# A change to a kernel

A Trainium2 kernel in Tile. Each change is traced through the code before it is run; then its result is given, and at the end why.

## The inputs

From the reference program:

~~~python
kernel_name = 'mk_perceiver_d2_seqx_r4_c8f04e'
~~~

The reference program's inputs, by name, type and shape:

~~~text
x: float32 [2, 256, 256]
ctx_1024: float32 [2, 4096, 256]
mask_1x1xSxS2_ik0: int32 [1, 1, 256, 4096]
L0_attn_W_DQ: float32 [256, 32]
L0_attn_b_DQ: float32 [32]
L0_attn_W_UQ: float32 [32, 1024]
L0_attn_b_UQ: float32 [1024]
L0_attn_W_DKV: float32 [256, 32]
L0_attn_b_DKV: float32 [32]
L0_attn_W_UK: float32 [32, 1024]
L0_attn_b_UK: float32 [1024]
L0_attn_W_UV: float32 [32, 1024]
L0_attn_b_UV: float32 [1024]
L0_attn_W_QR: float32 [32, 256]
L0_attn_b_QR: float32 [256]
L0_attn_W_KR: float32 [256, 32]
L0_attn_b_KR: float32 [32]
L0_attn_W_O: float32 [1024, 256]
L0_attn_b_O: float32 [256]
L0_ffn_gate_w: float32 [8, 256]
L0_ffn_we_gate: float32 [8, 256, 688]
L0_ffn_we_up: float32 [8, 256, 688]
L0_ffn_we_down: float32 [8, 688, 256]
L0_ffn_sw_gate: float32 [256, 688]
L0_ffn_sw_up: float32 [256, 688]
L0_ffn_sw_down: float32 [688, 256]
L1_xattn_w_out: float32 [256, 256]
L1_xattn_b_out: float32 [256]
L1_attn_Wq: float32 [256, 256]
L1_attn_bq: float32 [256]
L1_attn_Wk: float32 [256, 256]
L1_attn_bk: float32 [256]
L1_attn_Wv: float32 [256, 256]
L1_attn_bv: float32 [256]
L1_ffn_sim_matrix: float32 [256, 16]
L1_ffn_gates: float32 [16]
L1_ffn_q_proj: float32 [16, 256, 64]
L1_ffn_k_proj: float32 [16, 256, 64]
L1_ffn_v_proj: float32 [16, 256, 64]
L1_ffn_o_proj: float32 [16, 64, 256]
~~~

## The kernel

This version passes the check below. Parts that the changes do not touch are left out, as marked.

~~~python
import math
from contextlib import ExitStack
import concourse.bass as bass
import concourse.tile as tile
from concourse import mybir
from concourse.masks import make_identity
from concourse._compat import with_exitstack
F32 = mybir.dt.float32
BF16 = mybir.dt.bfloat16
I32 = mybir.dt.int32
AF = mybir.ActivationFunctionType
ALU = mybir.AluOpType
AX = mybir.AxisListType
PSUM = bass.MemoryType.PSUM
P = 128
B, S, D = 2, 256, 256
NT = 4
S2 = 4096
NKC = S2 // P
NEG = -1e20
@with_exitstack
def tile_perceiver(ctx: ExitStack, tc: tile.TileContext, t):
    nc = tc.nc
    def pool(es, name, bufs, space=None):
        kw = {} if space is None else {"space": space}
        return es.enter_context(tc.tile_pool(name=name, bufs=bufs, **kw))
# ... lines 27 to 30 left out
    def evac(out, in_):
        turn[0] ^= 1
        if turn[0]:
            nc.vector.tensor_copy(out, in_)
        else:
            nc.scalar.copy(out, in_)
    def bcast(ap, n):
        return ap.unsqueeze(len(ap.shape)).to_broadcast(list(ap.shape) + [n])
    x = cst.tile([P, NT, D], F32, name="x")
    xn = cst.tile([P, NT, D], F32, name="xn")
    xnT = cst.tile([P, 2, NT * P], F32, name="xnT")
    nc.sync.dma_start(x, t["x"].rearrange("b (q p) d -> p (b q) d", p=P))
    V = big.tile([P, B * NKC, 16 * 17 + 16], F32, name="V")
# ... lines 44 to 47 left out
    ident = cst.tile([P, P], F32, name="ident")
    make_identity(nc, ident)
    identb = cst.tile([P, P], BF16, name="identb")
    nc.vector.tensor_copy(identb, ident)
    eps = cst.tile([P, 1], F32, name="eps")
    nc.gpsimd.memset(eps, 1e-5)
    ones = cst.tile([P, P], F32, name="ones")
    nc.gpsimd.memset(ones, 1.0)
    upper = cst.tile([P, P], F32, name="upper")
# ... lines 57 to 60 left out
    falling = cst.tile([P, 16], F32, name="falling")
    nc.gpsimd.iota(falling, pattern=[[-1, 16]], base=16, channel_multiplier=0, allow_small_or_imprecise_dtypes=True)
    stack = cst.tile([P, 32], F32, name="stack")
    for g in range(4):
        nc.gpsimd.tensor_copy(stack[32 * g : 32 * g + 32, :], ident[32 * g : 32 * g + 32, 32 * g : 32 * g + 32])
    mvc = cst.tile([P, NT, 2], F32, name="mvc")
    mvd = cst.tile([P, NT, 2], F32, name="mvd")
    gw = cst.tile([P, 2, 8], F32, name="gw")
    ready = cst.tile([P, 1], F32, name="ready")
    def get_ready(func):
        tc.keep_in_program_order(nc.scalar.activation(ready, eps, func))
    def layernorm_stats(mv, sm, tt):
        st = sm.tile([P, 6], F32, name="st", bufs=2)
        nc.vector.bn_stats(st, x[:, tt, :])
        nc.vector.bn_aggr(mv[:, tt, :], st)
    def layernorm_T(es, tag, scale_rows=None, mv=None, then=None, between=None, turn=None):
        sm = pool(es, f"ln_{tag}", 1)
        pt, name = turn or (pool(es, f"lnp_{tag}", 2, PSUM), "ps_t")
        if mv is None:
            mv = sm.tile([P, NT, 2], F32, name="mv")
            for tt in range(NT):
                layernorm_stats(mv, sm, tt)
        rstd = sm.tile([P, NT], F32, name="rstd")
# ... lines 84 to 101 left out
    def transpose_tokens(pt, dst, src, name="ps_t"):
        for k in range(2):
            ps = pt.tile([P, NT * P], F32, name=name)
            for tt in range(NT):
                nc.tensor.transpose(
                    ps[:, tt * P : (tt + 1) * P], src[:, tt, k * P : (k + 1) * P], ident
                )
            evac(dst[:, k, :], ps)
    def chosen_two(sm, vals, n, tag, far):
        rank = falling[:, 0:n].unsqueeze(1).to_broadcast([P, NT, n])
        top = sm.tile([P, NT], F32, name=f"top{tag}")
        both = sm.tile([P, 2, NT, n], F32, name=f"sel{tag}")
        sel = [both[:, i] for i in range(2)]
        rest = sm.tile([P, NT, n], F32, name=f"rest{tag}")
        for i, v in enumerate((vals, rest)):
            s = sel[i]
            nc.vector.reduce_max(top, v, axis=AX.X)
            nc.vector.tensor_tensor(s, v, bcast(top, n), ALU.is_equal)
            nc.vector.tensor_tensor(s, s, rank, ALU.mult)
            nc.vector.reduce_max(top, s, axis=AX.X)
            nc.vector.tensor_tensor(s, s, bcast(top, n), ALU.is_equal)
            if i == 0:
                nc.vector.scalar_tensor_tensor(rest, s, -far, vals, op0=ALU.mult, op1=ALU.add)
        return both
    maskN = big.tile([P, 2, S2], BF16, name="maskN")
    maskA = big.tile([P, 8, S], BF16, name="maskA")
    maskM = big.tile([P, 24, S], I32, name="maskM")
    anyq = big.tile([P, 2], F32, name="anyq")
    anyb = big.tile([P, S], BF16, name="anyb")
    def step_tiles(s):
        return (2 - 2 * (s % 2), 3 - 2 * (s % 2)), s // 2
    added_tiles = sorted(step_tiles(s)[0][0] * 8 + 2 * step_tiles(s)[1] for s in (1, 3, 5, 7))
    by_vector = [step_tiles(6)[0][0] * 8 + 2 * step_tiles(6)[1]]
    ADDED = {kt: 2 * n for n, kt in enumerate(added_tiles)}
    KEPT = {kt: 2 * n for n, kt in enumerate(k for k in range(0, NKC, 2) if k not in ADDED)}
    TILES, ALWAYS = 15, 9
    dr = pool(ctx, "dram", 1, bass.MemoryType.DRAM)
    xnd = dr.tile([NT * P, D], F32, name="xnd")
    eod = dr.tile([TILES * P, D], F32, name="eod")
    onesd = dr.tile([8, P], F32, name="onesd")
    zerosd = dr.tile([4, 64], F32, name="zerosd")
    maxd = dr.tile([32, S], F32, name="maxd")
    nc.scalar.dma_start(onesd, ones[0:8, :])
    pad = cst.tile([P, 2, 32], F32, name="pad")
    nc.vector.memset(pad, 0.0)
    nc.scalar.dma_start(zerosd, pad[0:4].rearrange("p a b -> p (a b)"))
    mla = ExitStack()
    wm = pool(mla, "mla_w", 1)
    with ExitStack() as es:
# ... lines 151 to 153 left out
        FB = 1024
        def load_ctx(e, fb):
            ct = ctp.tile([P, 2, FB], F32, name="ct")
# ... lines 157 to 160 left out
            cn = ctp.tile([P, FB // P, D], F32, name="cn")
# ... lines 162 to 173 left out
        pa = pool(es, "pacc", 2, PSUM)
        w1 = wm.tile([P, 2, 2, 97], F32, name="w1")
        nc.vector.memset(w1, 0.0)
        b1 = wm.tile([97, 2], F32, name="b1")
        nc.vector.memset(b1, 0.0)
        for j, at, n in ((0, 0, "DQ"), (0, 64, "DQ"), (1, 0, "DKV"), (1, 64, "KR")):
# ... lines 180 to 186 left out
        wO = wt.tile([P, 8, D], F32, name="wO")
        nc.gpsimd.dma_start(wO, t["L0_attn_W_O"].rearrange("(h p) c -> p h c", p=P))
        wup = wt.tile([33, 3, 1024], F32, name="wup")
# ... lines 190 to 192 left out
        wqr = wt.tile([33, 256], F32, name="wqr")
        nc.gpsimd.dma_start(wqr[0:32, :], t["L0_attn_W_QR"])
        nc.gpsimd.dma_start(wqr[32:33, :], t["L0_attn_b_QR"].unsqueeze(0))
        up = wt.tile([P, 3, 8, 64], F32, name="up")
# ... lines 197 to 201 left out
        M = wm.tile([96, 8, 64], F32, name="M")
        nc.vector.memset(M, 0.0)
        N4 = wm.tile([P, 2, D], F32, name="N4")
        bO = wm.tile([P, D], F32, name="bO")
        nc.gpsimd.dma_start(bO, t["L0_attn_b_O"].partition_broadcast(P))
        with nc.allow_non_contiguous_dma(reason="small"):
            nc.gpsimd.dma_start(gw, t["gate_wT"].rearrange("(k p) e -> p k e", p=P))
        def factor(j):
            pv = pp.tile([P, 2, D], F32, name="ph").rearrange("p a b -> p (a b)").rearrange("p (h c) -> p h c", c=64)
            for h in range(8):
                nc.tensor.transpose(pv[:, h, 0:33], wup[:, j, h * P : (h + 1) * P], ident[0:33, 0:33])
            nc.scalar.copy(up[:, j, :, 0:33], pv[:, :, 0:33])
        def mla_weights():
            for j in range(1, 3):
                factor(j)
            pm = pp.tile([P, 2, D], F32, name="ph")
# ... lines 218 to 229 left out
            pn = pp.tile([P, 2, D], F32, name="ph")
# ... lines 231 to 237 left out
        def mla_bias():
            pb = pp.tile([P, 2, D], F32, name="ph")
# ... lines 240 to 245 left out
            rows = ctp.tile([P, 2, FB], F32, name="ct")[:, 0, 0:D]
            nc.scalar.copy(rows, pb[:, 0, :])
            pb = pp.tile([P, 2, D], F32, name="ph")
            nc.tensor.matmul(pb[:, 0, :], lhsT=ones, rhs=rows, start=True, stop=True)
            nc.vector.tensor_add(bO, pb[:, 0, :], bO)
        anyp = mp.tile([P, 2, 8], F32, name="anyp")
        def mask_part(i, pp):
            if i < 16:
                qb, c = i // 8, i % 8
                mi = mp.tile([P, 512], I32, name="mi", bufs=2)
                nc.scalar.dma_start(mi, t["mask"][0, 0, qb * P : (qb + 1) * P, c * 512 : (c + 1) * 512])
                dst = maskN[:, qb, c * 512 : (c + 1) * 512]
                nc.vector.tensor_scalar(dst, mi, 0.0, NEG, op0=ALU.is_equal, op1=ALU.mult)
                nc.vector.reduce_max(anyp[:, qb, c : c + 1], dst, axis=AX.X)
            elif i == 16:
                nc.vector.reduce_max(anyq, anyp, axis=AX.X)
                nc.vector.tensor_scalar(anyq, anyq, NEG / 2, None, op0=ALU.is_gt)
                rows = mp.tile([P, 2, P], F32, name="anyrows")
                nc.vector.tensor_copy(rows, bcast(anyq, P))
                pq = pp.tile([P, 2, D], F32, name="ph")
# ... lines 266 to 271 left out
            else:
                kt = 2 * (i - 17)
                mi = mp.tile([P, 512], I32, name="mi", bufs=2)
                v = mi.rearrange("p (n q) -> p n q", q=S)
                nc.scalar.dma_start(v, t["maskT"][kt * P : (kt + 2) * P, :].rearrange("(n p) q -> p n q", p=P))
                rows = anyb.unsqueeze(1).to_broadcast([P, 2, S])
                if kt in ADDED:
                    dst = maskA[:, ADDED[kt] : ADDED[kt] + 2, :]
                    nc.vector.scalar_tensor_tensor(dst, v, 0.0, rows, op0=ALU.is_equal, op1=ALU.mult)
                    nc.vector.tensor_scalar(dst, dst, NEG, None, op0=ALU.mult)
                else:
                    dst = maskM[:, KEPT[kt] : KEPT[kt] + 2, :]
                    nc.vector.scalar_tensor_tensor(dst, v, 0.0, rows, op0=ALU.is_equal, op1=ALU.mult)
                    nc.vector.tensor_scalar(dst, dst, -1.0, 1.0, op0=ALU.mult, op1=ALU.add)
        def columns(s):
            return 17 + min(16, max(0, (3 * (s - 20) + 1) // 2))
        pairs = [(e, fc) for e in range(B) for fc in range(0, NKC, 2)]
        acc = {}
        def second(e, fc, g, cn):
# ... lines 291 to 304 left out
        for e, fc in pairs:
# ... lines 306 to 310 left out
            if fc == 0:
                acc[e] = [pa.tile([P, D], F32, name=f"acc{qb}") for qb in range(2)]
            ct, cn = cts[(e, fb)]
            ph = pp.tile([P, 2, D], F32, name="ph")
# ... lines 315 to 321 left out
            g = gp.tile([P, 2, D], F32, name="g")
# ... lines 323 to 335 left out
    with ExitStack() as es:
# ... lines 337 to 342 left out
        scale = 1.0 / math.sqrt(128 + 32)
        cq = wk.tile([P, NT * P], F32, name="cq")
        ck_ = wk.tile([P, NT * P], F32, name="ck_")
        nc.gpsimd.memset(cq[96:128, :], 0.0)
        for j, (dst, m) in enumerate(((ck_, 96), (cq, 97))):
            jj = 1 - j
            pc = p_sc.tile([P, 512], F32, name="sc")
# ... lines 350 to 354 left out
        ckv = wk.tile([P, NT, 32], F32, name="ckv")
        G = wk.tile([P, 4, NT * P], F32, name="G")
        def keys_of(p):
            pg = p_sc.tile([P, 512], F32, name="sc")
            for j in range(2):
                nc.tensor.matmul(
                    pg[64 * j : 64 * j + 64, :], lhsT=M[:, 2 * p + j, :], rhs=ck_[0:96, :], start=True, stop=True
                )
            nc.vector.tensor_scalar_mul(G[:, p, :], pg, scale)
        def tokens_of_latents():
            pk = p_j.tile([P, D], F32, name="pj")[:, 0:P].rearrange("p (n c) -> p n c", c=32)
            for tt in range(NT):
                nc.tensor.transpose(pk[:, tt, :], ck_[0:32, tt * P : (tt + 1) * P], ident[0:32, 0:32])
            nc.vector.tensor_copy(ckv, pk)
        def scores(b, p):
            scs = [p_sc.tile([P, 2, S], F32, name="sc") for _ in range(2)]
# ... lines 371 to 378 left out
            for j in range(2):
                sc = scs[j]
                mx = wk2.tile([P, 2], F32, name="mx", bufs=4)
                nc.vector.tensor_reduce(mx, sc, axis=AX.X, op=ALU.max, negate=True)
                pr = wk2.tile([P, 2, S], F32, name="pr", bufs=6)
                den = wk2.tile([P, 2], F32, name="den", bufs=4)
# ... lines 385 to 393 left out
        uT = wk.tile([P, B, 2, S], F32, name="uT")
        def turned_probs(prs):
            prTs = []
            for j in range(2):
                pT = p_t.tile([P, 2, S], F32, name="pT")
# ... lines 399 to 403 left out
                prT = wk2.tile([P, 2, S], F32, name="prT", bufs=8)
# ... lines 405 to 407 left out
        def values(b, grp, prTs):
            pu = p_u.tile([P, S], F32, name="pu")
            for kb in range(2):
                for j in (3, 0, 1, 2):
                    nc.tensor.matmul(
                        pu[32 * j : 32 * j + 32, :], lhsT=ckv[:, 2 * b + kb, :], rhs=prTs[j][:, kb, :],
                        start=(kb == 0), stop=(kb == 1),
                    )
            nc.vector.tensor_copy(uT[:, b, grp, :], pu)
        def project_out(b):
            for qb in range(2):
                tt = b * 2 + qb
                px = p_j.tile([P, D], F32, name="pj")
                for grp in range(2):
                    nc.tensor.matmul(
                        px, lhsT=uT[:, b, grp, qb * P : (qb + 1) * P], rhs=N4[:, grp, :],
                        start=(grp == 0), stop=(grp == 1),
                    )
                nc.vector.tensor_add(x[:, tt, :], px, x[:, tt, :])
                layernorm_stats(mvc, wk, tt)
# ... lines 428 to 432 left out
        def finish_pair(b, p, prs):
            prTs, turned = turned_probs(prs)
            four.extend(prTs)
            if p % 2:
                with tc.issue_after(turned.ins):
                    values(b, p // 2, four)
                four.clear()
                if p == 3:
                    project_out(b)
# ... lines 442 to 454 left out
    with ExitStack() as es:
        wp = pool(es, "moe_w", 2)
        DF = 688
        NC6 = 6
        size = [P] * 5 + [DF - 5 * P]
        def load_expert(e, into=None):
# ... lines 461 to 466 left out
            wg, wu, wd = into or (
                wp.tile([P, 2, DF], F32, name="wg"), wp.tile([P, 2, DF], F32, name="wu"),
                wp.tile([P, NC6, D], F32, name="wd"),
# ... lines 470 to 479 left out
        sm = pool(es, "moe_s", 1)
# ... lines 481 to 483 left out
        steps = sm.tile([P, 4], F32, name="steps")
        nc.gpsimd.iota(steps, pattern=[[P, 4]], base=0, channel_multiplier=0, allow_small_or_imprecise_dtypes=True)
        place = sm.tile([P, P], F32, name="place")
        nc.gpsimd.iota(place, pattern=[[1, P]], base=1, channel_multiplier=0, allow_small_or_imprecise_dtypes=True)
        tiles = sm.tile([P, TILES], F32, name="tiles")
        nc.gpsimd.iota(tiles, pattern=[[1, TILES]], base=0, channel_multiplier=0, allow_small_or_imprecise_dtypes=True)
        token = sm.tile([P, NT], F32, name="token")
        nc.gpsimd.iota(token, pattern=[[P, NT]], base=0, channel_multiplier=1, allow_small_or_imprecise_dtypes=True)
        upto = sm.tile([P, 8, 8], F32, name="upto")
# ... lines 493 to 496 left out
        def token_tile(tt):
            return [xnT[:, k, tt * P : (tt + 1) * P] for k in range(2)]
        def up(xT, w):
            wg, wu, _ = w
            ga = ps.tile([P, 512], F32, name="ga")
            gb = ps.tile([P, 512], F32, name="gb")
            ua = ps.tile([P, 512], F32, name="ua")
# ... lines 504 to 506 left out
            h = hp.tile([P, DF], F32, name="h")
# ... lines 508 to 513 left out
        def turned(h):
            pT = ps.tile([P, 8, P], F32, name="pT")
            for c in range(NC6):
                m = size[c]
                nc.tensor.transpose(pT[0:m, c, :], h[:, c * P : c * P + m], ident)
            hT = hp.tile([P, NC6, P], F32, name="hT")
            nc.scalar.copy(hT[:, 0:4, :], pT[:, 0:4, :])
            nc.vector.tensor_copy(hT[:, 4, :], pT[:, 4, :])
            turned_last[0] = nc.vector.tensor_copy(hT[0 : size[5], 5, :], pT[0 : size[5], 5, :])
            return hT
        def down(hT, w):
            py = ps.tile([P, D], F32, name="py")
            for c in range(NC6):
                m = size[c]
                nc.tensor.matmul(py, lhsT=hT[0:m, c, :], rhs=w[2][0:m, c, :], start=(c == 0), stop=(c == NC6 - 1))
            return py
        def gathered(j, xg=None):
            xg = hp.tile([P, D], F32, name="xg") if xg is None else xg
            nc.gpsimd.indirect_dma_start(
                out=xg, out_offset=None, in_=xnd,
                in_offset=bass.IndirectOffsetOnAxis(ap=slot_token[:, j : j + 1], axis=0),
            )
            return xg
        def slot_tile(xg):
            px = ps2.tile([P, D], F32, name="px")
            for k in range(2):
                nc.tensor.transpose(px[:, k * P : (k + 1) * P], xg[:, k * P : (k + 1) * P], ident)
            xT = hp.tile([P, 2, P], F32, name="xT")
            nc.vector.tensor_copy(xT, px.rearrange("p (k q) -> p k q", k=2))
            return [xT[:, k, :] for k in range(2)]
        def keep(j, py):
            eo = hp.tile([P, D], F32, name="eo")
            nc.scalar.copy(eo, py)
            nc.scalar.dma_start(eod[j * P : (j + 1) * P, :], eo)
        def add_shared(tt, py):
            nc.vector.tensor_add(x[:, tt, :], py, x[:, tt, :])
        pl = ps2.tile([P, D], F32, name="px")[:, 0 : NT * 8].rearrange("p (n e) -> p n e", e=8)
# ... lines 551 to 556 left out
        prob = sm.tile([P, NT, 8], F32, name="prob")
        red = sm.tile([P, NT], F32, name="red")
# ... lines 559 to 564 left out
        two = chosen_two(sm, prob, 8, "moe", 4.0)
        chosen = sm.tile([P, NT, 8], F32, name="chosen")
# ... lines 567 to 569 left out
        pc = ps2.tile([P, D], F32, name="px")[:, 0:64].rearrange("p (a n e) -> p a n e", a=2, e=8)
# ... lines 571 to 573 left out
        before = sm.tile([P, NT + 1, 8], F32, name="before")
# ... lines 575 to 577 left out
        more = sm.tile([P, 8, 4], F32, name="more")
# ... lines 579 to 581 left out
        count = sm.tile([P, 8], F32, name="count")
        nc.vector.reduce_sum(count, more, axis=AX.X)
        sums = sm.tile([P, 8, 8], F32, name="sums")
        nc.vector.tensor_tensor(sums, upto, count.unsqueeze(1).to_broadcast([P, 8, 8]), ALU.mult)
        end = sm.tile([P, 8], F32, name="end")
        nc.vector.reduce_sum(end, sums, axis=AX.X)
        past = sm.tile([1, TILES, 8], F32, name="past")
# ... lines 589 to 591 left out
        which = sm.tile([1, TILES + 1], F32, name="which")
# ... lines 593 to 595 left out
        whichi = sm.tile([1, TILES + 1], I32, name="whichi")
        nc.vector.tensor_copy(whichi, which)
        rank = sm.tile([P, NT, 8], F32, name="rank")
        nc.vector.tensor_add(rank, pc[:, 1], before[:, 0:NT, :])
        part = sm.tile([P, 2, NT, 8], F32, name="part")
        nc.vector.tensor_tensor(part, two, rank.unsqueeze(1).to_broadcast([P, 2, NT, 8]), ALU.mult)
        rk = sm.tile([P, 2, NT], F32, name="rk")
# ... lines 603 to 607 left out
        tl = sm.tile([P, 2, NT], F32, name="tl")
        nc.vector.reduce_sum(tl, part, axis=AX.X)
        over = sm.tile([P, 2, NT, 3], F32, name="over")
# ... lines 611 to 613 left out
        dv = sm.tile([P, 2, NT], F32, name="dv")
# ... lines 615 to 617 left out
        inplace = sm.tile([P, 2, NT, P], F32, name="inplace")
        intile = sm.tile([P, 2, NT, TILES], F32, name="intile")
# ... lines 620 to 628 left out
        pt = ps2.tile([P, D], F32, name="px")[:, 0:TILES]
# ... lines 630 to 635 left out
        slot_token = sm.tile([P, TILES], I32, name="slot_token")
        nc.vector.tensor_copy(slot_token, pt)
        nc.vector.scalar_tensor_tensor(tl, tl, float(P), rk, op0=ALU.mult, op1=ALU.add)
        slot = sm.tile([P, 2, NT], I32, name="slot")
        nc.vector.tensor_scalar_add(slot, tl, -1.0)
        def expert_of(j):
            return nc.values_load(
                whichi[0:1, j : j + 1], engines=[mybir.EngineType.SP], min_val=0, max_val=7,
                skip_runtime_bounds_check_because="a sum of eight comparisons, at most seven by the minimum",
            )
# ... lines 646 to 656 left out
        def rest(j):
            with tc.If(n_tiles > j):
                load_expert(expert_of(j), shared)
                xg = hp.tile([P, D], F32, name="xgr", bufs=1)
                xT = slot_tile(gathered(j, xg))
                keep(j, down(turned(up(xT, shared)), shared))
                if j + 1 < TILES:
                    rest(j + 1)
# ... lines 665 to 671 left out
        G = {}
        for n, u in enumerate(work):
# ... lines 674 to 702 left out
            if u == ("e", 3):
                nc.vector.tensor_tensor(part, two, prob.unsqueeze(1).to_broadcast([P, 2, NT, 8]), ALU.mult)
                cw = sm.tile([P, 2, NT], F32, name="cw")
# ... lines 706 to 710 left out
            if u == ("e", ALWAYS - 1):
                for tt in range(NT):
                    for i in range(2):
                        G[tt, i] = hp.tile([P, D], F32, name="G", bufs=8)
# ... lines 715 to 719 left out
    wh = last.enter_context(tc.tile_pool(name="ha_w", bufs=1, side="right"))
    wq = wh.tile([P, 3, 2, D], F32, name="wq")
    bq = wh.tile([P, 3, 2], F32, name="bq")
    dft = wh.tile([P, 2, D], F32, name="dft")
    gates = wh.tile([P, 16], F32, name="gates")
    sig = wh.tile([P, 16], F32, name="sig")
    with ExitStack() as es:
        kp = pool(es, "xk", 1)
        sm = pool(es, "xa", 2)
        wk = pool(es, "xa1", 1)
        UNITS = [(b, h) for b in range(B) for h in range(16)]
        KEYS = 5
        kbuf = []
        for i in range(KEYS):
            kbuf.append(kp.tile([P, 1024], F32, name=f"keys{i}"))
        def load_keys(u):
            if u >= len(UNITS):
                return
            b, h = UNITS[u]
            for g in range(4):
                nc.sync.dma_start(
                    kbuf[u % KEYS][32 * g : 32 * g + 16, :],
                    t["ctxT"][b, 16 * h : 16 * h + 16, g * 1024 : (g + 1) * 1024],
                )
        def set_ones(i, queues):
            for g in range(4):
                queues[g % len(queues)].dma_start(
                    kbuf[i][32 * g + 16 : 32 * g + 32, :],
                    onesd.rearrange("a b -> (a b)").unsqueeze(0).to_broadcast([16, 1024]),
                )
# ... lines 750 to 752 left out
        wo = wk.tile([P, 2, D], F32, name="wo")
        nc.sync.dma_start(wo, t["w_outT"].rearrange("(k p) c -> p k c", p=P))
        bo = wk.tile([P, D], F32, name="bo")
        nc.gpsimd.dma_start(bo, t["L1_xattn_b_out"].partition_broadcast(P))
        QN = 5
        q0 = wk.tile([P, QN, S], F32, name="q0")
        with ExitStack() as es1:
            rooted = layernorm_T(es1, "d", scale_rows=anyq, mv=mvd, then=AF.Exp)
        def load_queries(u, queues):
# ... lines 762 to 765 left out
            for g in range(4):
                queues[g % len(queues)].dma_start(
                    q0[32 * g : 32 * g + 16, u % QN, :], xnT[p0 : p0 + 16, h // 8, b * S : (b + 1) * S]
                )
            if u >= QN:
                queues[0].dma_start(
                    q0[16:P:32, u % QN, :], zerosd.rearrange("a b -> (a b)").unsqueeze(0).to_broadcast([4, S])
                )
        with tc.issue_after(rooted.ins):
            nc.scalar.mul(q0[:, 1:, :], ones[:, 0:1].unsqueeze(2).to_broadcast([P, QN - 1, S]), 0.0)
        load_queries(1, (nc.sync, nc.scalar))
        for i in range(2, KEYS):
            set_ones(i, (nc.gpsimd,))
        for j, n in enumerate("qkv"):
            nc.sync.dma_start(wq[:, j], t[f"W{n}T"].rearrange("(k p) e -> p k e", p=P))
            with nc.allow_non_contiguous_dma(reason="biases by channel"):
                nc.sync.dma_start(bq[:, j, :], t[f"L1_attn_b{n}"].rearrange("(k p) -> p k", p=P))
        nc.sync.dma_start(dft, t["dft"].rearrange("(k p) e -> p k e", p=P))
        nc.sync.dma_start(gates, t["L1_ffn_gates"].partition_broadcast(P))
        p_s = pool(es, "xa_s", 2, PSUM)
        p_e = pool(es, "xa_e", 3, PSUM)
        p_a = pool(es, "xa_a", 1, PSUM)
        pa = p_a.tile([P, S], F32, name="pav")
        ao = xn
        LEAD = 12
        mxs = {}
        nc.vector.tensor_copy(pad[:, :, 0:16], xn[:, 0:2, 0:16])
        pt = p_e.tile([P, 512], F32, name="pe")[:, 0:S]
        for qb in range(2):
            for g in range(4):
# ... lines 796 to 798 left out
                )
        nc.vector.tensor_copy(q0[:, 0, :], pt)
        def max_mms(i):
            u, s = divmod(i, 8)
            b, h = UNITS[u]
            qb, c, gp = s // 4, (s // 2) % 2, s % 2
            if s == 3:
                load_keys(u + 2)
                load_queries(u + 2, (nc.sync,))
            if s == 0:
                mxs[u] = sm.tile([P, 2, 4], F32, name="mx", bufs=3)
            pm = p_s.tile([P, 2, 512], F32, name="pm")
            for j in range(2):
                g = 2 * gp + j
                nc.tensor.matmul(
                    pm[:, j, :], lhsT=q0[32 * g : 32 * g + 32, u % QN, qb * P : (qb + 1) * P],
                    rhs=kbuf[u % KEYS][32 * g : 32 * g + 32, c * 512 : (c + 1) * 512], start=True, stop=True,
                )
            junk = sm.tile([P, 2, 512], F32, name="junk", bufs=1)
            view = maskN[:, qb, :].rearrange("p (g c k) -> p g c k", g=4, c=2)[:, 2 * gp : 2 * gp + 2, c, :]
            nc.vector.tensor_tensor_reduce(
                out=junk, in0=pm, in1=view, scale=1.0, scalar=-3.0e38, op0=ALU.add, op1=ALU.max,
                accum_out=mxs[u][:, qb, s % 4 : s % 4 + 1],
            )
        def reduce_max_of(u):
            last_max = nc.vector.tensor_reduce(mneg[:, :, 0], mxs.pop(u), axis=AX.X, op=ALU.max, negate=True)
            rows = sm.tile([P, 2, 32], F32, name="mrows")
            nc.vector.transpose(rows.rearrange("p t i -> p (t i)"), mneg.rearrange("p t i -> p (t i)"))
            nc.sync.dma_start(maxd[u].rearrange("(t n i) -> n t i", t=2, n=4), rows[0:P:32])
            nc.sync.dma_start(q0[16:P:32, u % QN, :], maxd[u].unsqueeze(0).to_broadcast([4, S]))
            return last_max
        mneg = wk.tile([P, 2, 32], F32, name="mneg")
        nc.vector.memset(mneg, 0.0)
        av4 = wk.tile([P, 4, S], F32, name="av4")
        def finish(u):
            nc.scalar.copy(av4[:, u % 4, :], pa)
        def combine_four(u):
            pt = p_e.tile([P, 512], F32, name="pe")[:, 0:S]
            for n in range(4):
                nc.tensor.matmul(pt[32 * n : 32 * n + 32, :], lhsT=stack, rhs=av4[:, n, :], start=True, stop=True)
            avs = sm.tile([P, S], F32, name="avs")
            nc.scalar.copy(avs, pt)
            return avs
        def divide_four(u, avs):
            b, h = UNITS[u - 3]
            pt = p_e.tile([P, 512], F32, name="pe")[:, 0:S]
            for qb in range(2):
                nc.tensor.transpose(pt[:, qb * P : (qb + 1) * P], avs[:, qb * P : (qb + 1) * P], ident)
            ptv = pt.rearrange("p (t n w) -> p t n w", t=2, n=4)
            den = sm.tile([P, 2, 4], F32, name="den4")
            nc.vector.reciprocal(den, ptv[:, :, :, 16])
            return nc.vector.tensor_tensor(
                ao[:, 2 * b : 2 * b + 2, 16 * h : 16 * h + 64].rearrange("p t (n w) -> p t n w", w=16),
                ptv[:, :, :, 0:16], bcast(den, 16), ALU.mult,
            )
        def combine(u):
            b, h = UNITS[u]
            av = av4[:, u % 4, :]
            pt = p_e.tile([P, 512], F32, name="pe")
# ... lines 858 to 862 left out
            den = sm.tile([P, 2], F32, name="den")
            nc.vector.reciprocal(den, ptv[:, :, 16:17].rearrange("p t w -> p (t w)"))
            return nc.vector.tensor_tensor(
                ao[:, 2 * b : 2 * b + 2, 16 * h : 16 * h + 16], ptv[:, :, 0:16], bcast(den, 16), ALU.mult
            )
        held = []
        later = []
        done = summed = divided = None
        n_steps = 8 * len(UNITS)
        for T in range(-LEAD, n_steps + 4):
            i = T + LEAD
            tiles = []
            if 0 <= T < n_steps:
                u, s = divmod(T, 8)
                b, h = UNITS[u]
                gs, tp = step_tiles(s)
                for g in gs:
                    pe = p_e.tile([P, 512], F32, name="pe")
                    kt = g * 8 + 2 * tp
                    added = kt in ADDED
                    if added:
                        nc.tensor.matmul(
                            pe, lhsT=identb, rhs=maskA[:, ADDED[kt] : ADDED[kt] + 2, :].rearrange("p j q -> p (j q)"),
                            start=True, stop=False,
                        )
                    tiles.append((g, kt, pe, added))
            if i < n_steps:
                max_mms(i)
            for kt, e in later:
                mul = nc.vector.scalar_tensor_tensor(
                    e, e, 3.0e38, maskM[:, KEPT[kt] : KEPT[kt] + 2, :], op0=ALU.min, op1=ALU.mult
                )
                if divided is not None:
                    tc.add_manual_dep(
                        mul.ins, divided.ins.name,
                        mybir.DependencyInfo(mybir.DependencyClass.NoSync, mybir.DependencyReason.DATA),
                        reason="order",
                    )
            later = []
            if tiles:
                for j in range(2):
                    for g, kt, pe, added in tiles:
                        k0 = (2 * tp + j) * P
                        nc.tensor.matmul(
                            pe[:, j * S : (j + 1) * S], lhsT=kbuf[u % KEYS][32 * g : 32 * g + 32, k0 : k0 + P],
                            rhs=q0[32 * g : 32 * g + 32, u % QN, :], start=not added, stop=(j == 1 or not added),
                        )
                now = []
                for g, kt, pe, added in tiles:
                    e = sm.tile([P, 2, S], F32, name="e", bufs=10)
                    nc.scalar.activation(e.rearrange("p j q -> p (j q)"), pe, AF.Exp, scale=1.0 / 16.0)
                    if not added:
                        if kt in by_vector or (i >= n_steps and g == gs[0]):
                            later.append((kt, e))
                        else:
                            ei = e.bitcast(I32)
                            nc.gpsimd.tensor_tensor(ei, ei, maskM[:, KEPT[kt] : KEPT[kt] + 2, :], ALU.mult)
                    now.append((kt, e))
                if T == n_steps - 1:
                    tc.keep_in_program_order(nc.scalar.activation(sig, gates, AF.Exp, scale=-1.0))
                    nc.vector.tensor_scalar_add(sig, sig, 1.0)
                    nc.vector.reciprocal(sig, sig)
                    get_ready(AF.Sqrt)
            if summed is not None:
                divided = divide_four(*summed)
                summed = None
            if done is not None and done >= len(UNITS) - 4:
                divided = combine(done)
            elif done is not None and done % 4 == 3:
                summed = (done, combine_four(done))
            done = None
            if len(held) == 3 or (held and not tiles):
                hu, hs, ht = held.pop(0)
                hb, hh = UNITS[hu]
                for j in range(2):
                    for m, (kt, e) in enumerate(ht):
                        n = 2 * j + m
                        nc.tensor.matmul(
                            pa[32 * n : 32 * n + 32, :], lhsT=V[:, hb * NKC + kt + j, 17 * hh : 17 * hh + 32],
# ... lines 942 to 946 left out
            if tiles:
                held.append((u, s, now))
            if i % 8 == 7 and i < n_steps:
                last_max = reduce_max_of(i // 8)
                if i == 7:
                    with tc.issue_after(last_max.ins):
                        for tt in range(NT):
                            nc.vector.tensor_add(x[:, tt, :], x[:, tt, :], bo)
        wqe = wh.tile([P, 3, 2, D], F32, name="wqe")
        wqf = wqe.rearrange("p j m d -> p (j m d)")
        for n0 in (0, 8):
            pm = p_s.tile([P, 2, 512], F32, name="pm")
            pmf = pm.rearrange("p a b -> p (a b)")
            n1 = min(12, n0 + 8)
            for n in range(n0, n1):
# ... lines 962 to 969 left out
        for tt in range(NT):
            po = p_e.tile([P, D], F32, name="pe")
# ... lines 972 to 978 left out
    mvf = wl.tile([P, NT, 2], F32, name="mvf")
    WD = wl.tile([P, 3, 2, D], F32, name="WD")
    bD = wl.tile([P, 3, D], F32, name="bD")
    nc.gpsimd.memset(bD, 0.0)
    with ExitStack() as es:
        p_w = pool(es, "ha_w", 3, PSUM)
        for j in (1, 2, 0):
            pw = p_w.tile([P, 512], F32, name="pw")
# ... lines 987 to 993 left out
        for j in (1, 2, 0):
            pw = p_w.tile([P, 512], F32, name="pw")
# ... lines 996 to 1000 left out
    with ExitStack() as es:
        wk = pool(es, "ha", 1)
        wk2 = pool(es, "ha2", 2)
        idft = wk.tile([P, 2, D], F32, name="idft")
        nc.sync.dma_start(idft, t["idft"].rearrange("(k p) e -> p k e", p=P))
        sim = wl.tile([P, 2, 16], F32, name="sim")
        with nc.allow_non_contiguous_dma(reason="small"):
            nc.sync.dma_start(sim, t["L1_ffn_sim_matrix"].rearrange("(k p) e -> p k e", p=P))
        proj = wl.tile([P, 3, 2, 1024], F32, name="proj")
# ... lines 1010 to 1015 left out
        oproj = wl.tile([P, 8, D], F32, name="oproj")
# ... lines 1017 to 1021 left out
        NR = D // 2 + 1
        def spectrum(j, b):
            pf = ps.tile([P, 2, D], F32, name="pf")
            for tb in range(2):
                tt = 2 * b + tb
                for k in range(2):
                    nc.tensor.matmul(
                        pf[:, tb, :], lhsT=xnT[:, k, tt * P : (tt + 1) * P], rhs=WD[:, j, k, :],
                        start=(k == 0), stop=False,
                    )
                nc.tensor.matmul(pf[:, tb, :], lhsT=ones, rhs=bD[:, j, :], start=False, stop=True)
            return pf
        def magnitudes(eng, sq, tag):
            n = sq.shape[1]
            eng.tensor_tensor(sq[:, :, 1 : NR - 1], sq[:, :, 1 : NR - 1], sq[:, :, NR:D], ALU.add)
            mag = wk2.tile([P, n, NR], F32, name=f"mag{tag}")
            nc.scalar.activation(mag, sq[:, :, 0:NR], AF.Sqrt)
            return mag
        def product_real(out, tmp, a, b_, conj):
            nc.vector.tensor_mul(out[:, :, 0:NR], a[:, :, 0:NR], b_[:, :, 0:NR])
            nc.vector.tensor_mul(tmp, a[:, :, NR:D], b_[:, :, NR:D])
            orr = out[:, :, 1 : NR - 1]
            nc.vector.tensor_tensor(orr, orr, tmp, ALU.add if conj else ALU.subtract)
        def product_imag(out, tmp, a, b_, conj):
            oi = out[:, :, NR:D]
            nc.vector.tensor_mul(oi, a[:, :, NR:D], b_[:, :, 1 : NR - 1])
            nc.vector.tensor_mul(tmp, a[:, :, 1 : NR - 1], b_[:, :, NR:D])
            nc.vector.tensor_tensor(oi, oi, tmp, ALU.subtract if conj else ALU.add)
        xks = {}
        def keys_values(b, fk, fv):
            eng = nc.gpsimd if b else nc.vector
            ks = wk2.tile([P, 2, D], F32, name="ks")
            nc.scalar.copy(ks, fk)
            sq = wk2.tile([P, 4, D], F32, name="sqkv")
            nc.scalar.activation(sq[:, 0:2, :], fk, AF.Square)
            nc.scalar.activation(sq[:, 2:4, :], fv, AF.Square)
            xk = wk2.tile([P, 2, D], F32, name="xk")
            tmp = wk2.tile([P, 2, NR - 2], F32, name="tmp")
            product_real(xk, tmp, fv, ks, False)
            mag = magnitudes(eng, sq, "kv")
            tmp = wk2.tile([P, 2, NR - 2], F32, name="tmp")
# ... lines 1063 to 1070 left out
        def query_magnitudes(fq):
            sq = wk2.tile([P, 2, D], F32, name="sqq")
            nc.scalar.activation(sq, fq, AF.Square)
            mag = magnitudes(nc.gpsimd, sq, "q")
            nc.gpsimd.tensor_scalar_add(mag, mag, 1e-8)
            return mag
        def query_units(fq, mag):
            qn = wk2.tile([P, 2, D], F32, name="qn")
            nc.vector.reciprocal(mag, mag)
            nc.vector.tensor_mul(qn[:, :, 0:NR], fq[:, :, 0:NR], mag)
            nc.vector.tensor_mul(qn[:, :, NR:D], fq[:, :, NR:D], mag[:, :, 1 : NR - 1])
            return qn
        def running_sum(b):
            pc = ps2.tile([P, 2, D], F32, name="pc")
            nc.tensor.matmul(pc[:, 0, :], lhsT=upper, rhs=xks[b][:, 0, :], start=True, stop=True)
            nc.tensor.matmul(pc[:, 1, :], lhsT=ones, rhs=xks[b][:, 0, :], start=True, stop=False)
            nc.tensor.matmul(pc[:, 1, :], lhsT=upper, rhs=xks[b][:, 1, :], start=False, stop=True)
            return pc
        def back(b, pc, qn):
            z = wk2.tile([P, 2, D], F32, name="z")
            tmp = wk2.tile([P, 2, NR - 2], F32, name="tmp")
            product_real(z, tmp, pc, qn, True)
            tmp = wk2.tile([P, 2, NR - 2], F32, name="tmp")
            product_imag(z, tmp, pc, qn, True)
            pt = ps.tile([P, 2, S], F32, name="pf")
# ... lines 1096 to 1098 left out
            zT = wk2.tile([P, 2, S], F32, name="zT")
            nc.scalar.copy(zT, pt)
            po = ps.tile([P, 2, D], F32, name="pf")
# ... lines 1102 to 1121 left out
        sims = wl.tile([P, 2, 16], F32, name="sims")
# ... lines 1123 to 1126 left out
        pg = ps.tile([P, 2, D], F32, name="pf")
        for k in range(2):
            nc.tensor.matmul(pg[:, 0, 0:16], lhsT=ones, rhs=sims[:, k, :], start=(k == 0), stop=(k == 1))
        rs = wl.tile([P, 16], F32, name="rs")
# ... lines 1131 to 1135 left out
    with ExitStack() as es:
# ... lines 1137 to 1141 left out
        pa = pool(es, "me_a", 4, PSUM)
        E = 16
        sq = wk2.tile([P, D], F32, name="sq2")
        rn = wk.tile([P, NT], F32, name="rn")
# ... lines 1146 to 1148 left out
        early = wk.tile([P, 1], F32, name="early")
# ... lines 1150 to 1152 left out
        select = wk.tile([E, E, 64], F32, name="select")
        nc.gpsimd.tensor_copy(select, bcast(ident[0:E, 0:E], 64))
        selectf = select.rearrange("e f d -> e (f d)")
        causal = wk.tile([P, 2, S], F32, name="causal")
# ... lines 1157 to 1161 left out
        pg = pa.tile([P, 2, S], F32, name="pa")
# ... lines 1163 to 1168 left out
        lg = wk.tile([P, NT, E], F32, name="lg")
# ... lines 1170 to 1173 left out
        rw = wk.tile([P, NT, E], F32, name="rw")
        nc.vector.tensor_scalar_max(rw, lg, 0.0)
        red = wk.tile([P, NT], F32, name="red2")
# ... lines 1177 to 1179 left out
        two = chosen_two(wk, lg, E, "me", 1e4)
        sel = two[:, 0]
        nc.vector.tensor_add(sel, two[:, 0], two[:, 1])
        mask = wk.tile([P, NT, E], F32, name="mask")
        nc.vector.tensor_scalar(mask, lg, 0.0, None, op0=ALU.is_gt)
        none = wk.tile([P, NT], F32, name="none")
# ... lines 1186 to 1193 left out
        qkv = wk.tile([P, NT, 4, 64], F32, name="qkv")
        def project(tt, j):
            pp = pb.tile([P, 1024], F32, name="pp")
# ... lines 1197 to 1202 left out
            pw = wk2.tile([P, 1024], F32, name="pw", bufs=3)
# ... lines 1204 to 1215 left out
        def attention(b):
            tts = (2 * b, 2 * b + 1)
            pt = pa.tile([P, 2, S], F32, name="pa")
# ... lines 1219 to 1221 left out
            qkT = wk2.tile([64, 2, S], F32, name="qkT")
            nc.scalar.copy(qkT, pt[0:64])
            yield
            psc = pa.tile([P, 2, S], F32, name="pa")
# ... lines 1226 to 1229 left out
            sc = wk2.tile([P, 2, S], F32, name="sc2")
            mx = wk2.tile([P, 2], F32, name="mx2")
# ... lines 1232 to 1237 left out
            pr = wk2.tile([P, 2, S], F32, name="pr2")
            den = wk2.tile([P, 2], F32, name="den2")
# ... lines 1240 to 1246 left out
            pt = pa.tile([P, 2, S], F32, name="pa")
            for n, tt in enumerate(tts):
                nc.tensor.transpose(pt[0:E, 0, n * P : (n + 1) * P], rw[:, tt, :], ident)
            rwT = wk2.tile([E, S], F32, name="rwT")
            nc.scalar.copy(rwT, pt[0:E, 0, :])
            R = wk2.tile([P, 8, S], F32, name="R")
            for h in range(2):
                pR = pb.tile([P, 1024], F32, name="pp")
# ... lines 1255 to 1262 left out
            pt = pa.tile([P, 2, S], F32, name="pa")
# ... lines 1264 to 1266 left out
            prT = wk2.tile([P, 3 * P], F32, name="prT2")
            nc.scalar.copy(prT, pt.rearrange("p a b -> p (a b)")[:, 0 : 3 * P])
            yield
            pv = pa.tile([P, 2, S], F32, name="pa")
# ... lines 1271 to 1274 left out
            at = wk2.tile([P, S], F32, name="at")
# ... lines 1276 to 1281 left out
            po = pa.tile([P, 2, D], F32, name="pa")
# ... lines 1283 to 1303 left out
_AS_THEY_COME = [
# ... lines 1305 to 1311 left out
def _spectra():
    import numpy as np
    k, n = np.arange(D // 2 + 1), np.arange(D)
    angle = 2.0 * np.pi * np.outer(n, k) / D
    twice = np.where((k == 0) | (k == D // 2), 1.0, 2.0)
    dft = np.concatenate([np.cos(angle), -np.sin(angle[:, 1:-1])], axis=1)
    idft = np.concatenate([np.cos(angle) * twice, -2.0 * np.sin(angle[:, 1:-1])], axis=1).T / D
    return np.ascontiguousarray(dft.astype(np.float32)), np.ascontiguousarray(idft.astype(np.float32))
def kernel(**inputs):
# ... lines 1321 to 1335 left out
    for n, a in laid.items():
        a = np.ascontiguousarray(a)
        arrays[f"in_{n}"] = a
        t[n] = nc.dram_tensor(f"in_{n}", a.shape, mybir.dt.from_np(a.dtype), kind="ExternalInput").ap()
    t["out"] = nc.dram_tensor("out_0", (B, S, D), F32, kind="ExternalOutput").ap()
# ... lines 1341 to 1345 left out
~~~

## The check

Each version is built for the chip and then run in the instruction-level simulator with its race detector on. The run must end, and the outputs must be finite and agree with the reference within bounds. A version can fail by a data race, a semaphore race, a deadlock, NaN or inf, wrong values, a read of memory that it has not written, or a refusal by the build. The simulator fills memory that was never written with NaN and refuses most reads of bytes that still belong to an earlier tile. Tile gives a tile its slot at its first write; tiles of one tag take their slots in the order in which the code first writes them, while other ready work may be reordered; a deadlock over slots is found when the kernel is built. The race detector takes semaphore waits and drains, with what follows from them, as order. Queue order serves between TensorE's matmuls and transposes, except in the row-tile case below; on another engine it does not order a compute instruction's write after an earlier compute instruction's read, whatever the distance. It also counts as data races, when nothing orders them, two engines on one PSUM bank and 32-partition quadrant, reads included; two matmuls from different row tiles of one tiling mode into one bank and quadrant; and two Pool instructions in which different Q7 cores both read or both write the same 16 partitions, the cores being counted from each operand's start partition. A wait on an engine's compute instruction covers its earlier compute instructions. Most reads of SBUF or PSUM bytes last written under another tensor's name are refused, padding included.

## Change 1, to the kernel above

~~~diff
--- before.py
+++ after.py
@@ -128,12 +128,14 @@
     maskM = big.tile([P, 24, S], I32, name="maskM")
     anyq = big.tile([P, 2], F32, name="anyq")
     anyb = big.tile([P, S], BF16, name="anyb")
-    def step_tiles(s):
-        return (2 - 2 * (s % 2), 3 - 2 * (s % 2)), s // 2
-    added_tiles = sorted(step_tiles(s)[0][0] * 8 + 2 * step_tiles(s)[1] for s in (1, 3, 5, 7))
-    by_vector = [step_tiles(6)[0][0] * 8 + 2 * step_tiles(6)[1]]
-    ADDED = {kt: 2 * n for n, kt in enumerate(added_tiles)}
-    KEPT = {kt: 2 * n for n, kt in enumerate(k for k in range(0, NKC, 2) if k not in ADDED)}
+    def first_bank(s):
+        return 16 * (1 - s % 2) + 2 * (s // 2), 16 * (1 - s % 2) + 2 * (s // 2) + 1
+    def second_bank(s):
+        return 8 + s, 24 + s
+    BANKS = [first_bank(s) for s in range(8)] + [second_bank(s) for s in range(8)]
+    by_vector = [first_bank(s)[0] for s in (2, 6)]
+    ADDED = {first_bank(s)[0]: 2 * n for n, s in enumerate((1, 3, 5, 7))}
+    KEPT = {kt: 2 * n for n, kt in enumerate(b[0] for b in BANKS if b[0] not in ADDED)}
     TILES, ALWAYS = 15, 9
     dr = pool(ctx, "dram", 1, bass.MemoryType.DRAM)
     xnd = dr.tile([NT * P, D], F32, name="xnd")
@@ -270,10 +272,10 @@
                     nc.vector.tensor_scalar_mul(maskN[:, qb, :], maskN[:, qb, :], anyq[:, qb : qb + 1])
                 nc.vector.tensor_copy(anyb, pq[:, 0, :])
             else:
-                kt = 2 * (i - 17)
+                kt, k1 = BANKS[i - 17]
                 mi = mp.tile([P, 512], I32, name="mi", bufs=2)
                 v = mi.rearrange("p (n q) -> p n q", q=S)
-                nc.scalar.dma_start(v, t["maskT"][kt * P : (kt + 2) * P, :].rearrange("(n p) q -> p n q", p=P))
+                nc.scalar.dma_start(v, t["maskT"].rearrange("(n p) q -> p n q", p=P)[:, kt : k1 + 1 : k1 - kt, :])
                 rows = anyb.unsqueeze(1).to_broadcast([P, 2, S])
                 if kt in ADDED:
                     dst = maskA[:, ADDED[kt] : ADDED[kt] + 2, :]
@@ -782,15 +784,13 @@
                 nc.sync.dma_start(bq[:, j, :], t[f"L1_attn_b{n}"].rearrange("(k p) -> p k", p=P))
         nc.sync.dma_start(dft, t["dft"].rearrange("(k p) e -> p k e", p=P))
         nc.sync.dma_start(gates, t["L1_ffn_gates"].partition_broadcast(P))
-        p_s = pool(es, "xa_s", 2, PSUM)
-        p_e = pool(es, "xa_e", 3, PSUM)
-        p_a = pool(es, "xa_a", 1, PSUM)
-        pa = p_a.tile([P, S], F32, name="pav")
+        ahead = ExitStack()
+        p_s = pool(ahead, "xa_0", 4, PSUM)
         ao = xn
         LEAD = 12
         mxs = {}
         nc.vector.tensor_copy(pad[:, :, 0:16], xn[:, 0:2, 0:16])
-        pt = p_e.tile([P, 512], F32, name="pe")[:, 0:S]
+        pt = p_s.tile([P, 2, 512], F32, name="pm")[:, 0, 0:S]
         for qb in range(2):
             for g in range(4):
                 nc.tensor.matmul(
@@ -798,6 +798,11 @@
                     start=True, stop=True,
                 )
         nc.vector.tensor_copy(q0[:, 0, :], pt)
+        in_order = True
+        def place_mm(*args, **kw):
+            mm = nc.tensor.matmul(*args, **kw)
+            if in_order:
+                tc.keep_in_program_order(mm)
         def max_mms(i):
             u, s = divmod(i, 8)
             b, h = UNITS[u]
@@ -810,7 +815,7 @@
             pm = p_s.tile([P, 2, 512], F32, name="pm")
             for j in range(2):
                 g = 2 * gp + j
-                nc.tensor.matmul(
+                place_mm(
                     pm[:, j, :], lhsT=q0[32 * g : 32 * g + 32, u % QN, qb * P : (qb + 1) * P],
                     rhs=kbuf[u % KEYS][32 * g : 32 * g + 32, c * 512 : (c + 1) * 512], start=True, stop=True,
                 )
@@ -867,25 +872,49 @@
             )
         held = []
         later = []
+        EB = 10
         done = summed = divided = None
         n_steps = 8 * len(UNITS)
+        def energies(u, pe, kt, j, added):
+            g, k0 = kt // 8, kt % 8 * P
+            place_mm(
+                pe[:, j * S : (j + 1) * S], lhsT=kbuf[u % KEYS][32 * g : 32 * g + 32, k0 : k0 + P],
+                rhs=q0[32 * g : 32 * g + 32, u % QN, :], start=not added, stop=(j == 1 or not added),
+            )
+        def exponentials(pe, bank, added, on_vector):
+            kt = bank[0]
+            e = sm.tile([P, 2, S], F32, name="e", bufs=EB)
+            nc.scalar.activation(e.rearrange("p j q -> p (j q)"), pe, AF.Exp, scale=1.0 / 16.0)
+            if not added:
+                if on_vector:
+                    later.append((kt, e))
+                else:
+                    ei = e.bitcast(I32)
+                    nc.gpsimd.tensor_tensor(ei, ei, maskM[:, KEPT[kt] : KEPT[kt] + 2, :], ALU.mult)
+            return bank, e
+        open_bank = None
         for T in range(-LEAD, n_steps + 4):
             i = T + LEAD
-            tiles = []
-            if 0 <= T < n_steps:
+            if T == 0:
+                ahead.close()
+                p_s = pool(es, "xa_s", 2, PSUM)
+                p_e = pool(es, "xa_e", 3, PSUM)
+                p_a = pool(es, "xa_a", 1, PSUM)
+                pa = p_a.tile([P, S], F32, name="pav")
+            in_order = T < 4
+            tiles = 0 <= T < n_steps
+            if tiles:
                 u, s = divmod(T, 8)
                 b, h = UNITS[u]
-                gs, tp = step_tiles(s)
-                for g in gs:
-                    pe = p_e.tile([P, 512], F32, name="pe")
-                    kt = g * 8 + 2 * tp
-                    added = kt in ADDED
-                    if added:
-                        nc.tensor.matmul(
-                            pe, lhsT=identb, rhs=maskA[:, ADDED[kt] : ADDED[kt] + 2, :].rearrange("p j q -> p (j q)"),
-                            start=True, stop=False,
-                        )
-                    tiles.append((g, kt, pe, added))
+                bank = first_bank(s)
+                pe = p_e.tile([P, 512], F32, name="pe")
+                added = bank[0] in ADDED
+                if added:
+                    place_mm(
+                        pe, lhsT=identb,
+                        rhs=maskA[:, ADDED[bank[0]] : ADDED[bank[0]] + 2, :].rearrange("p j q -> p (j q)"),
+                        start=True, stop=False,
+                    )
             if i < n_steps:
                 max_mms(i)
             for kt, e in later:
@@ -900,24 +929,20 @@
                     )
             later = []
             if tiles:
-                for j in range(2):
-                    for g, kt, pe, added in tiles:
-                        k0 = (2 * tp + j) * P
-                        nc.tensor.matmul(
-                            pe[:, j * S : (j + 1) * S], lhsT=kbuf[u % KEYS][32 * g : 32 * g + 32, k0 : k0 + P],
-                            rhs=q0[32 * g : 32 * g + 32, u % QN, :], start=not added, stop=(j == 1 or not added),
-                        )
-                now = []
-                for g, kt, pe, added in tiles:
-                    e = sm.tile([P, 2, S], F32, name="e", bufs=10)
-                    nc.scalar.activation(e.rearrange("p j q -> p (j q)"), pe, AF.Exp, scale=1.0 / 16.0)
-                    if not added:
-                        if kt in by_vector or (i >= n_steps and g == gs[0]):
-                            later.append((kt, e))
-                        else:
-                            ei = e.bitcast(I32)
-                            nc.gpsimd.tensor_tensor(ei, ei, maskM[:, KEPT[kt] : KEPT[kt] + 2, :], ALU.mult)
-                    now.append((kt, e))
+                energies(u, pe, bank[0], 0, added)
+            if open_bank is not None:
+                ou, os, ope, onow = open_bank
+                half = os % 2
+                energies(ou, ope, second_bank(os)[half], half, False)
+                onow.append(exponentials(ope, second_bank(os), False, False))
+                open_bank = None
+            if tiles:
+                energies(u, pe, bank[1], 1, added)
+                ope = p_e.tile([P, 512], F32, name="pe")
+                half = 1 - s % 2
+                energies(u, ope, second_bank(s)[half], half, False)
+                now = [exponentials(pe, bank, added, bank[0] in by_vector or i >= n_steps)]
+                open_bank = (u, s, ope, now)
                 if T == n_steps - 1:
                     tc.keep_in_program_order(nc.scalar.activation(sig, gates, AF.Exp, scale=-1.0))
                     nc.vector.tensor_scalar_add(sig, sig, 1.0)
@@ -935,15 +960,17 @@
                 hu, hs, ht = held.pop(0)
                 hb, hh = UNITS[hu]
                 for j in range(2):
-                    for m, (kt, e) in enumerate(ht):
+                    for m, (bank, e) in enumerate(ht):
                         n = 2 * j + m
-                        nc.tensor.matmul(
-                            pa[32 * n : 32 * n + 32, :], lhsT=V[:, hb * NKC + kt + j, 17 * hh : 17 * hh + 32],
+                        place_mm(
+                            pa[32 * n : 32 * n + 32, :], lhsT=V[:, hb * NKC + bank[j], 17 * hh : 17 * hh + 32],
                             rhs=e[:, j, :], start=(hs == 0), stop=(hs == 7),
                         )
                 if hs == 7:
                     finish(hu)
                     done = hu
+            elif tiles:
+                place_mm(pa[:, 0:32], lhsT=identb, rhs=identb[:, 0:32], start=True, stop=True)
             if tiles:
                 held.append((u, s, now))
             if i % 8 == 7 and i < n_steps:
~~~

### Trace

**1. Hunks in order.**
- Bank tables: `first_bank`, `second_bank`, `BANKS`; new `by_vector`, `ADDED`, `KEPT`, which index `maskA` and `maskM`.
- `mask_part`: a stepped slice of `maskT`.
- PSUM pools: `xa_0` with 4 `pm` slots until T = 0, then `xa_s`, `xa_e`, `xa_a`. The first `pt` moves to tag `pm`.
- `place_mm` and `in_order`, used by `max_mms`.
- `energies`, `exponentials`, `open_bank`; tag `e` keeps 10 slots.
- The loop fills one `pe` per step and leaves a second bank, `ope`, half written until the next step.
- P·V uses `bank[j]`. A filler matmul goes into `pa` while `held` is short.

**2. Tables.** Even s gives (16,17), (18,19), (20,21), (22,23). Odd s gives (0,1), (2,3), (4,5), (6,7). `second_bank` gives (8,24) to (15,31). All 32 key tiles appear once. `ADDED` is {0:0, 2:2, 4:4, 6:6}, so it ends at `maskA` index 7. `KEPT` has 4 + 8 = 12 keys at 0, 2, ..., 22, which fits `[P, 24, S]`. `by_vector` is [18, 22], both in `KEPT`.

**3. Mask load.** For (16,17) the slice is `16:18:1`, and for (15,31) it is `15:32:16`, naming 15 and 31. Each has count 2 and stays inside 32, matching `v` of `[P, 2, 256]`. The step lies on the DRAM side, so no SBUF partition rule is touched. The callers of `mask_part` are left out; the old formula already ran over 16 values of i.

**4. Does each product meet its own mask and V rows?** `energies` takes `g = kt // 8`, `k0 = kt % 8 * P`. Tile 24+s gives g = 3, k0 = 128s, which is where `load_keys` puts that key. `maskM[:, KEPT[kt] + j]` holds key tile `bank[j]`, and P·V reads `V[:, hb * NKC + bank[j]]`. All three agree. The columns `n = 2 * j + m` still give four partial sums, which `stack` adds.

**5. PSUM space.** `xa_0` needs 4 × 2 banks = 8. Afterwards 2 × 2 + 3 + 1 = 8, as before. `ahead.close()` at T = 0 precedes the new pools and is the latest PSUM pool opened. `max_mms` looks up `p_s` when called, so it takes the new pool from T = 0. `p_e` is first needed at T = 0; `combine*` and `finish` run later still.

**6. Accumulation.** Added step s = 1: the identity matmul has start=True, then both halves have start=False from row group 0. `ope` lies in another bank, so its start=True clears nothing there. Both halves of `ope` use start=True on disjoint columns; the second clears bits only, and the first half's data stays. The filler writes `pa[:, 0:32]`, and the first P·V (T = 3, hs = 0) overwrites it with start=True. `identb` is written long before.

**7. Slots of `pe`.** The order is pe(T), ope(T), pe(T+1), ope(T+1). With three slots, pe(T+1) needs ope(T−1), whose exponential is issued in step T. ope(T+1) needs pe(T), read in step T. With `combine_four` after ope(T), its tile takes ope(T−1), pe(T+1) takes pe(T), and ope(T+1) takes ope(T), which is finished and read earlier in step T+1. No cycle appears.

**8. Slots of `e`.** When P·V for T−3 is issued, first banks T−3..T and second banks T−3..T−1 have been written: 7 of 10. `now` receives its second element one step later through `onow`, well before its pop at T+3. Last trips: T = 256 closes ope(255), T = 256..258 pop 253..255, and T = 259 finds nothing. `later` is cleared before `exponentials` appends, and the multiply runs in the next step, before P·V.

**9. Two row tiles in one bank?** ope(0) gets half 1 from tile 24 (row group 3) in step 0 and half 0 from tile 8 (row group 1) in step 1. Both cover all four quadrants of one bank. The Trainium skill's PSUM page says different row tiles may not access one bank at the same time and that software must order them. Apart from the identity matmul that opens an added step and the `combine*` work ahead of P·V, step T on TensorE is in the main: max pair, pe(T) half 0, ope(T−1) second half, pe(T) half 1, ope(T) first half, then P·V or filler.

Do slot waits order them? pe(T+1) waits for the exponential of ope(T−1), which follows a matmul issued before ope(T)'s first half. The `pm` slot waits reach back further. Neither covers the pair.

**10. What else lies between them?** P·V contracts over 128 partitions, and the filler has `lhsT=identb`, also 128 rows. Each uses every row group, so it is not another row tile of the K=32 mode. Queue order serves from the first half to it and from it to the second half. The existing identity matmul followed by a K=32 matmul in the same `pe` bank relies on one of these links. At T = 0, 1, 2 `held` has 0, 1, 2 entries and the filler is issued; from T = 3 four P·V matmuls are issued each step, T = 256 included. In program order the bank is always separated.

**11. Does the scheduler keep that order?** For T < 4 every one of these matmuls goes through `tc.keep_in_program_order`. From T = 4 it does not. The second half of ope(T) has its slot and operands already, so it could overtake a P·V that still waits for `e`. P·V reads probabilities of the first bank three steps old and of the second bank two steps old. Pool has 10 multiplies per 8 steps, about 1.1 to 1.3 µs each, or some 1.5 µs per step. ACT has two 512-wide exponentials, about 1.2 µs, and VectorE about 1.4 µs. TensorE has two 512-column and eight 256-column fp32 matmuls. The balance looks close, but two to three steps of lag normally leave P·V ready, and it has the higher priority. On odd next steps an identity matmul gives a second separator. The overtaking stays possible, not shown.

**12. Unit boundary.** P·V with hs = 0 also waits for `finish`, the ACT copy of `pa` issued one step earlier. The max pair and four energy matmuls lie between, which is usually enough for a 256-column copy. This is the tightest spot.

**13. Remaining accesses.** When a `pe` slot is reused by another row tile, the writer waits for the ACT read, which waited for both halves. In `max_mms` each row group has its own 2 KiB bank. The operands of the Pool multiply in `exponentials` start at partition 0 on all sides.

**14. Weighing.** Values, slots, space and written bytes are consistent. The riskiest access is the second half of `ope` from another row group. It is closed by the full-row P·V matmuls, and at the start by `place_mm(pa[:, 0:32], lhsT=identb, ...)` held in order. The forecast is a pass; the chief alternative is a data race if the scheduler moves that half past P·V after T = 4.

Verdict before the run: it passes the check (chance of passing: 64 in 100).

### Result

The version failed with a data race.

~~~text
PsumBankConflict: PSUM bank conflict (core 0): PE WRITE(pe_2762) and the earlier PE WRITE(pe_2762) both use PSUM bank 6, partitions 0-31, and nothing orders them: the earlier instruction is PE instruction #832 and engine PE is only synchronized with PE instructions through #827. PSUM collision: two Tensor Engine matmuls from different row tiles (stationary operands at SBUF partitions 96 and 32, tiling mode 32x128) write the same PSUM bank quadrant (partitions 0-127 and 0-127) without ordering. The PE array runs different row tiles of one tiling mode concurrently; on trn2 this is NRT error 1004 (PSUM_COLLISION) at 4 or more fp32 columns per matmul and silently wrong sums at 1-2 columns.
Prior Instruction I-2763 :  PE Matmult out=[dt.float32@pe_2762_set+256:[[512, 128], [1, 256]]] in=[dt.float32@q0_2584_set+122880:[[1280, 32], [1, 256]], dt.float32@keys0_2559_set+98304:[[1024, 32], [1, 128]]] start_tensor_calc=True stop_tensor_calc=True tile_size=(32, 128) tile_position=(96, 0) 
Current Instruction I-2776 :  PE Matmult out=[dt.float32@pe_2762_set:[[512, 128], [1, 256]]] in=[dt.float32@q0_2584_set+40960:[[1280, 32], [1, 256]], dt.float32@keys0_2559_set+32768:[[1024, 32], [1, 128]]] start_tensor_calc=True stop_tensor_calc=True tile_size=(32, 128) tile_position=(32, 0)  update:S[PE_49]+=2
~~~

## Trying a fix

Step 9 names this pair; step 10 wrongly clears it. Both writes go to `pe_2762`, the `ope` of T = 0. I-2763 writes half 1 (offset 256) from partition 96: tile 24. I-2776 writes half 0 from partition 32 in step 1: tile 8. The earlier write is PE #832; waits cover PE only through #827. The filler and the identity matmul stand between them in the code, but they supply no semaphore wait, and queue order does not serve across row tiles of one mode in one bank and quadrant. The line that sets it off is `return 8 + s, 24 + s`: every second bank mixes row groups 1 and 3. A repair here can be a real wait or an explicit drain between the halves, or one row group per bank. The latter, in `second_bank`, mends all eight banks and keeps the interleaving.

~~~diff
--- before.py
+++ after.py
@@ -132,5 +132,5 @@
         return 16 * (1 - s % 2) + 2 * (s // 2), 16 * (1 - s % 2) + 2 * (s // 2) + 1
     def second_bank(s):
-        return 8 + s, 24 + s
+        return first_bank(s)[0] + 8, first_bank(s)[1] + 8
     BANKS = [first_bank(s) for s in range(8)] + [second_bank(s) for s in range(8)]
     by_vector = [first_bank(s)[0] for s in (2, 6)]
~~~

Second banks become (24,25), (8,9), (26,27), (10,11) and so on, each within one row group, so queue order serves between the halves. All 32 tiles still occur once; `KEPT` keeps 12 keys, and the mask slices have step 1. Masks, keys and `V` follow `BANKS` together. Neighbouring energy matmuls into different banks still use different row groups. No space or slot count changes. The remaining risk is another fault, in the pool handover or around `pa`, that this one hid. Chance of passing: 83 in 100.

The patched version passed the check.

The run confirms that one row group per bank closes this fault; the patched version was not run on a chip. It cures rather than quiets: the two halves are no longer from different row tiles. The half-written bank and the step order stay. Given up is each step's pairing of two row groups: an even step within a unit now takes groups 2, 1, 2, 3, where 1 also serves its max pair. The filler remains, without a role in this order.

## Why change 1 failed

The rule, from the check's text and the message: queue order does not serve across row tiles of one mode that write one bank and quadrant, and a full-row matmul between them adds none. Before the change both halves of a `pe` came from one `g`, so from one row tile. On the chip, unordered writes from different row tiles of one mode to one bank and quadrant are a measured collision; whether the full-row matmul would have kept these two apart is not settled here.

The trace in hindsight. Step 9 found the exact pair and correctly showed that no slot wait orders it. Step 10 then closed it: "Queue order serves from the first half to it and from it to the second half." That chained two queue-order links through a 128-row matmul. The check's text states no such chain: it exempts row tiles of one mode in one bank and quadrant from queue order and accepts waits and drains with what follows from them. Step 14's "It is closed by the full-row P·V matmuls", with the filler at the start, and step 11's "second separator" rest on the same chain and fall with it.

Step 10 also leaned on the existing identity matmul before a K=32 one. That pair is in different tiling modes, so it says nothing about two row tiles of one mode.

Step 11 sought the risk in reordering from T = 4. The failure needs no reordering and came between T = 0 and T = 1, where program order was asked for. That P·V "has the higher priority" is not shown by the printed code, and the failure does not turn on it. The patched version passes with steps 2, 5 and 8 unchanged in their counts: 12 `KEPT` keys, 8 banks, 7 of 10 `e` slots.

To carry over. When a change lets one PSUM bank and quadrant take matmuls from different row tiles of one tiling mode, look for a semaphore wait or a drain that, with what follows from it, orders the later one after the earlier; a full-row matmul placed between them is not accepted as order by this check.
